# A change to a kernel

A Trainium2 kernel in raw Bass. Each change is traced through the code before it is run; then its result is given, and at the end why.

## The inputs

From the reference program:

~~~python
kernel_name = 'mk_perceiver_d1_seqx_r8_88a35f'
~~~

The reference program's inputs, by name, type and shape:

~~~text
x: float32 [16, 64, 256]
ctx_2048: float32 [16, 128, 256]
itok_BxS_0_1023: int32 [16, 64]
L0_xattn_W_kvc: float32 [256, 64]
L0_xattn_W_dq: float32 [256, 96]
L0_xattn_W_uq: float32 [96, 2048]
L0_xattn_W_qr: float32 [96, 1024]
L0_xattn_W_uk: float32 [64, 2048]
L0_xattn_W_kr: float32 [64, 64]
L0_xattn_W_uv: float32 [64, 2048]
L0_xattn_W_o: float32 [2048, 256]
L0_attn_W_qkv: float32 [768, 256]
L0_attn_b_qkv: float32 [768]
L0_attn_W_out: float32 [256, 256]
L0_attn_b_out: float32 [256]
L0_ffn_router_w: float32 [256, 64]
L0_ffn_router_bias: float32 [64]
L0_ffn_wg: float32 [64, 256, 64]
L0_ffn_wu: float32 [64, 256, 64]
L0_ffn_wd: float32 [64, 64, 256]
L0_ffn_swg: float32 [2, 256, 256]
L0_ffn_swu: float32 [2, 256, 256]
L0_ffn_swd: float32 [2, 256, 256]
~~~

## The kernel

This version passes the check below. Parts that the changes do not touch are left out, as marked.

~~~python
from contextlib import ExitStack
import concourse.bass as bass
from concourse import mybir
ALU = mybir.AluOpType
ACT = mybir.ActivationFunctionType
F32 = mybir.dt.float32
BF16 = mybir.dt.bfloat16
I32 = mybir.dt.int32
U32 = mybir.dt.uint32
AX = mybir.AxisListType
P = 128
NB, LQ, D = 16, 64, 256
LK = 128
N = NB * LQ
NT = N // P
BT = P // LQ
DC = D // P
H, HD = 16, 128
KVC, QC, R = 64, 96, 64
HALF = R // 2
LOOKBACK = 8
XSCALE = float((HD + R) ** -0.5)
HPAIR = H // 2
SD = D // H
ASCALE = float(SD ** -0.5)
NEG = -1e30
EPS = 1e-5
E, F, TOPK = 64, 64, 4
NSH, HS = 2, 256
CAP = P
SLOTS = N * TOPK
NBLK = (SLOTS + E * (CAP - 1)) // CAP
QB = 4
QBUF = 4
NQ = -(-NBLK // (QB * QBUF)) * QBUF
NBLK = NQ * QB
WROW = 2 * DC * F + D // 2
GB = 4
SUB_STEPS = 2
GATE_STEPS = SUB_STEPS + 4 + 2 * TOPK
LATE = 8
ORDER = [("x", 1), ("y", 18), ("b", 1), ("x", 2), ("a", 0), ("x", 3), ("b", 2), ("x", 4), ("a", 0.5),
         ("b", 3), ("e", 4), ("x", 5), ("x", 6), ("x", 7), ("a", 1), ("e", 0), ("x", 8), ("a", 2), ("s", 0),
         ("a", 3), ("x", 9), ("s", 1), ("b", 4), ("x", 10), ("e", 1), ("s", 2), ("x", 11), ("b", 5),
         ("b", 6), ("a", 4), ("x", 12), ("s", 3), ("a", 4.5), ("x", 12.5), ("x", 14), ("e", 2),
         ("x", 13), ("a", 4.7), ("a", 5), ("e", 5), ("b", 7), ("x", 16), ("b", 7.5), ("x", 15), ("b", 9),
         ("e", 3), ("a", 6), ("x", 17)]
E_FIRST = 4
E_LAST = 6
PICKS = 12
WAVES = 12
def build(nc, x, ctx, seg, w_kvc, w_dq, w_uqT, w_qr, w_ukuvT, w_kr, w_o, w_qkv_T, b_qk, b_v,
          w_out_T, b_out, router_w, router_b, w_exp, swg, swu, swd, rope_k, rope_q, out, xs, ys):
    stack = ExitStack()
    with stack:
        def sb(name, shape, dt=F32):
            return stack.enter_context(nc.sbuf_tensor(name, shape, dt))
        def sem(name):
            return stack.enter_context(nc.semaphore(name))
        x_sb = sb("x_sb", [P, NT, D])
# ... lines 61 to 74 left out
        QN = sb("QN", [P, H, KVC + R])
        QN_flat = QN[:, :, :].rearrange("p a b -> p (a b)")
        QT = sb("QT", [P, BT, H, LQ])
        QT_flat = QT[:, :, :, :].rearrange("p a b c -> p (a b c)")
        xpT = sb("xpT", [P, BT, HPAIR, P])
# ... lines 80 to 94 left out
        neg_mask = sb("neg_mask", [P, NT, LK], BF16)
        key_iota = sb("key_iota", [P, LK])
        seg_f = sb("seg_f", [P, NT])
        e_iota = sb("e_iota", [P, E])
        half_neg = sb("half_neg", [P, 1])
        stats = sb("stats", [P, 3, 6])
        held = sb("held", [P, 1])
        mv = sb("mv", [P, 3, 2])
        rstd = sb("rstd", [P, 3, 2])
        rn = sb("rn", [P, D])
        rnT = sb("rnT", [P, DC, P])
        xn = sb("xn", [P, D])
        xnT = sb("xnT", [P, DC, P])
        ctxT = sb("ctxT", [P, DC, BT, LK])
        qcT = sb("qcT", [QC, P])
        KK = sb("KK", [P, BT, LK])
        kr_a = sb("kr_a", [P, BT * LK])
        kr_b = sb("kr_b", [P, BT * LK])
        kv_nat = sb("kv_nat", [P, BT, KVC + 1])
# ... lines 114 to 117 left out
        ON = sb("ON", [P, BT, HPAIR, KVC])
        OT = sb("OT", [P, H // 4, 2, BT, LQ])
# ... lines 120 to 145 left out
        GW = 512 * DC
# ... lines 147 to 170 left out
        ZW = 2048
# ... lines 172 to 179 left out
        ps = stack.enter_context(nc.psum_tensor("ps", [P, 8, 512], F32))
        def bank(b):
            return ps[:, b, :]
# ... lines 183 to 190 left out
        ld_x, ld_ctx, ld_w1, ld_w2, ld_small, ld_late, st_out = (sem(n) for n in (
            "ld_x", "ld_ctx", "ld_w1", "ld_w2", "ld_small", "ld_late", "st_out"))
# ... lines 193 to 205 left out
        S = {n: sem(n) for n in names}
        def done(eng, name, t):
            if isinstance(t, int) and t < 0:
                return
            eng.wait_ge(S[name], t + 1)
        ZEROS = NBLK * CAP * D // P // ZW
        def g_not_first(g):
            return not isinstance(g, int) or g >= QBUF
# ... lines 214 to 216 left out
        def form_uqk(g):
            bk = bank(4 + g)
            return ([(bk[0:QC, j * KVC:(j + 1) * KVC], st_uqT[:, 4 * g + j, :], st_kuvT[:, 0, 4 * g + j, :])
                     for j in range(4)],
                    uqk_sb[:, 4 * g:4 * g + 4, :], bk[0:QC, 0:4 * KVC].rearrange("p (h n) -> p h n", h=4))
        def form_uvo(g):
            bk = bank(5 + g % 3)
            return ([(bk[(j // 2) * KVC:(j // 2 + 1) * KVC, (j % 2) * D:(j % 2 + 1) * D],
                      st_kuvT[:, 1, 4 * g + j, :], w_o_sb[:, 4 * g + j, :]) for j in range(4)],
                    uvo_sb[:, g, :, :], bk.rearrange("p (r d) -> p r d", r=2))
        SETUP = 8
        block = stack.enter_context(nc.Block())
        def interleave(steps, t_x, t_a, t_b):
            tiles = {"x": t_x, "y": t_a, "a": t_a, "b": t_b}
            for kind, what in ORDER:
                if kind == "e":
                    first = t_a is not None
                    if t_x is None and kind in steps and first == (what < E_FIRST):
                        steps[kind](what)
                elif kind == "s":
                    if t_a is None and kind in steps and t_x == 0:
                        steps[kind](what)
                elif tiles[kind] is not None and (kind, what) in steps:
                    steps[(kind, what)](tiles[kind])
        def run_tiles(eng, steps):
            interleave(steps, 0, None, None)
            interleave(steps, 1, 0, None)
            with eng.Fori(2, NT) as t:
                interleave(steps, t, t - 1, t - 2)
            interleave(steps, None, NT - 1, NT - 2)
            interleave(steps, None, None, NT - 1)
        def halves(buf):
            return buf[:, 0:GW], buf[:, GW:2 * GW], buf[:, 2 * GW:3 * GW].rearrange("p (n d) -> p n d", d=D)
        def run_quads(eng, step):
            for g in range(QBUF):
                step(g, g, 0)
            with eng.Fori(1, NQ // QBUF - 1) as i:
                for k in range(QBUF):
                    step(QBUF * i + k, k, i)
            for g in range(NQ - QBUF, NQ):
                step(g, g % QBUF, g // QBUF)
        def shared_hidden(eng, ops, u):
            k = u % 2
            done(eng, "f_silu", u)
            done(eng, "f_hT_pe", u - 2)
            done(eng, "f_hid", u - 1)
            ops.tensor_tensor(hid[:, k, :], silu[:, k, :], bank(2), ALU.mult).then_inc(S["f_hid"], 1)
        def shared_result(eng, ops, u):
            done(eng, "f_y_pe", u)
            done(eng, "f_acc", u - 1)
            ops.tensor_tensor(x_sb[:, u, :], x_sb[:, u, :], bank(3)[:, 0:D],
                              ALU.add).then_inc(S["f_acc"], 1)
        @block.sync
        def _(sp):
# ... lines 271 to 273 left out
            sp.dma_start(w_qr_sb[:, :], w_qr).then_inc(ld_w1, 16)
            sp.dma_start(st_kuvT[:, 1, :, :], w_ukuvT[:, 1, :, :]).then_inc(ld_late, 16)
            sp.dma_start(w_o_sb, w_o.rearrange("(h p) d -> p h d", p=HD)).then_inc(ld_late, 16)
            sp.dma_start(w_qkvT[:, :, :], w_qkv_T).then_inc(ld_late, 16)
            sp.dma_start(w_outT[:, :, :], w_out_T).then_inc(ld_late, 16)
            sp.dma_start(bqk_sb[:, :], b_qk).then_inc(ld_late, 16)
            sp.dma_start(bv_sb[:, :], b_v.rearrange("(o d) -> o d", o=1).to_broadcast([P, D])).then_inc(ld_late, 16)
            sp.dma_start(bout_sb[:, :], b_out.rearrange("(o d) -> o d", o=1).to_broadcast([P, D])).then_inc(ld_late, 16)
            sp.dma_start(x_sb[:, 1:, :], xr[:, 1:, :]).then_inc(ld_late, 16)
            sp.dma_start(rb_sb[:, :], router_b.rearrange("(o e) -> o e", o=1).to_broadcast([P, E])).then_inc(ld_r, 16)
            sp.dma_start(rw_sb[:, :, :], router_w.rearrange("(p c) e -> p c e", c=DC)).then_inc(ld_r, 16)
            def load_ctx(t):
                done(sp, "x_ctxT_pe", t - 1)
                sp.dma_start(ctx_sb[:, :, :], ctxr[t]).then_inc(ld_ctx, 16)
# ... lines 288 to 302 left out
            def load_tokens(g, k):
                if g_not_first(g):
                    done(sp, "q_xT_pe", g - QBUF)
                sp.dma_start(x_blk[k].rearrange("p (j d) -> p j d", j=QB),
                             xs.rearrange("(g j p) d -> g p j d", j=QB, p=P)[g]).then_inc(ld_tok[k], 16)
# ... lines 308 to 324 left out
            for t in range(NT):
                done(sp, "combined", TOPK * t + TOPK - 1)
                sp.dma_start(outr[:, t, :], x_sb[:, t, :]).then_inc(st_out, 16)
            sp.wait_ge(st_out, 16 * NT)
        @block.gpsimd
        def _(pool):
# ... lines 331 to 334 left out
            g.memset(causal[:, :, :], 0.0).then_inc(zeroed, 1)
            g.memset(half_neg[:, :], -0.5).then_inc(zeroed, 1)
            g.memset(kv_nat[:, :, KVC:KVC + 1], 1.0).then_inc(consts, 1)
            g.memset(v_nat[:, :, :, :], 0.0).then_inc(consts, 1)
# ... lines 339 to 346 left out
            g.iota(part_iota[:, :], pattern=[[0, 1]], base=0, channel_multiplier=1,
                   allow_small_or_imprecise_dtypes=True).then_inc(consts, 1)
            pool.wait_ge(zeroed, 6)
            pool.wait_ge(consts, 7)
            g.tensor_scalar(e_scaled[:, :], e_iota[:, :], 1.0 / CAP, None, ALU.mult).then_inc(consts, 1)
            g.affine_select(out=tri[:, :], in_=ones_b[:, :], compare_op=ALU.is_ge, fill=0.0,
                            base=-1, pattern=[[1, P]], channel_multiplier=-1).then_inc(consts, 1)
# ... lines 354 to 360 left out
                            fill=NEG, base=0, pattern=[[-LQ, BT], [-1, LQ]],
                            channel_multiplier=1).then_inc(consts, 1)
            g.affine_select(out=head_of[:, :], in_=ones_f[:, 0:P // SD], compare_op=ALU.is_ge,
                            fill=0.0, base=0, pattern=[[-SD, P // SD]],
                            channel_multiplier=1).then_inc(mask_step, 1)
            pool.wait_ge(mask_step, 1)
            g.affine_select(out=head_of[:, :], in_=head_of[:, :], compare_op=ALU.is_ge,
                            fill=0.0, base=SD - 1, pattern=[[SD, P // SD]],
                            channel_multiplier=-1).then_inc(consts, 1)
            def x_rstd(t):
                done(pool, "x_veps", t)
                g.tensor_tensor(rstd[:, 0, 1:2], rstd[:, 0, 0:1], half_neg[:, :], ALU.pow).then_inc(S["x_rstd"], 1)
            def x_qn(t):
                done(pool, "x_sin0", t)
                hh = H // 2
                g.tensor_tensor(QN[:, 0:hh, KVC:], QN[:, 0:hh, KVC:], rt_b[:, 0:hh, :], ALU.add).then_inc(S["x_qn0"], 1)
            def a_rstd(t):
                done(pool, "a_veps", t)
                g.tensor_tensor(rstd[:, 1, 1:2], rstd[:, 1, 0:1], half_neg[:, :], ALU.pow).then_inc(S["a_rstd"], 1)
            def a_qbd(t):
                done(pool, "a_q", t)
                done(pool, "a_s_pe", t - 1)
                for b in range(BT):
                    for c in range(DC):
                        last = g.tensor_tensor(
                            qbd[:, b, c, :, :],
                            qT[:, c, b * LQ:(b + 1) * LQ].unsqueeze(1).to_broadcast([P, P // SD, LQ]),
                            head_of[:, :].unsqueeze(2).to_broadcast([P, P // SD, LQ]), ALU.mult)
                        last.then_inc(S["a_qbd"], 1)
            def a_resb(t):
                done(pool, "x_res", t)
                done(pool, "a_stat", t)
                done(pool, "a_norm", t)
                if isinstance(t, int) and t == 0:
                    pool.wait_ge(ld_late, 16 * LATE)
                g.tensor_tensor(x_sb[:, t, :], x_sb[:, t, :], bout_sb[:, :], ALU.add).then_inc(S["a_resb"], 1)
            def r_rstd(t):
                pool.wait_ge(S["r_pick"], PICKS * t + 3)
                g.tensor_tensor(rstd[:, 2, 1:2], rstd[:, 2, 0:1], half_neg[:, :], ALU.pow).then_inc(S["r_rstd"], 1)
            def r_scatter(t):
                pool.wait_ge(zero_done, 16 * ZEROS)
                pool.wait_ge(S["r_slot"], WAVES * t + WAVES)
                g.tensor_tensor(held_p[:, 0:1], half_neg[:, :], half_neg[:, :], ALU.mult)
                for j in range(TOPK):
                    g.indirect_dma_start(
                        out=xs, out_offset=bass.IndirectOffsetOnAxis(ap=slot_now[:, j:j + 1], axis=0),
                        in_=rn[:, :], in_offset=None).then_inc(scattered, 16)
            run_tiles(pool, {("b", 3): r_rstd, ("b", 9): r_scatter, ("x", 1): x_rstd, ("x", 8): x_qn,
                             ("a", 0): a_rstd, ("a", 2): a_qbd, ("a", 3): a_resb})
            def store_quad(gq, k, _):
                done(pool, "q_y", gq)
                pool.dma_start(ys.rearrange("(g j p) d -> g p j d", j=QB, p=P)[gq],
                               y_blk[k].rearrange("p (j d) -> p j d", j=QB)).then_inc(st_y[k], 16)
            run_quads(pool, store_quad)
            for k in range(QBUF):
                pool.wait_ge(st_y[k], 16 * (NQ // QBUF))
            for n in range(TOPK * NT):
                t, j = divmod(n, TOPK)
# ... lines 419 to 423 left out
        def _(dve):
            v = nc.vector
            def turned_key_weights():
                dve.wait_ge(ld_w2, 48)
                v.tensor_scalar(w_kr_rot[:, 0:HALF], w_kr_sb[:, HALF:R], -1.0, None, ALU.mult).then_inc(masks, 1)
                v.tensor_copy(w_kr_rot[:, HALF:R], w_kr_sb[:, 0:HALF]).then_inc(masks, 1)
            def band_masks():
# ... lines 431 to 438 left out
                v.tensor_tensor(dist, key_iota[:, :].unsqueeze(1).to_broadcast([P, NT, LK]),
                                seg_f[:, :].unsqueeze(2).to_broadcast([P, NT, LK]), ALU.subtract).then_inc(masks, 1)
                dve.wait_ge(masks, 4)
                v.tensor_scalar(dist2, dist, 0.0, NEG, ALU.is_gt, ALU.mult).then_inc(masks, 1)
                v.tensor_scalar(dist, dist, float(-LOOKBACK), NEG, ALU.is_lt, ALU.mult).then_inc(masks, 1)
                dve.wait_ge(masks, 6)
                v.tensor_tensor(neg_mask[:, :, :], dist, dist2, ALU.add).then_inc(masks, 1)
                dve.wait_ge(masks, 7)
            def keep(n, formed):
                _, dst, src = formed
                dve.wait_ge(su_pe, n + 1)
                v.tensor_copy(dst, src).then_inc(su_ev, 1)
            def s_uvo(g):
                keep(4 + g, form_uvo(g))
                if g == 3:
                    v.memset(zeros, 0.0).then_inc(su_ev, 1)
            def norm_stats(t, k, pre, before):
                if before:
                    done(dve, before, t)
                elif isinstance(t, int):
                    dve.wait_ge(*((ld_x, 16) if t == 0 else (ld_late, 16 * LATE)))
                v.memset(held[:, :], 0.0)
                v.bn_stats(stats[:, k, :], x_sb[:, t, :]).then_inc(S[pre + "_stat"], 1)
                done(dve, pre + "_stat", t)
                v.memset(held[:, :], 0.0)
                v.bn_aggr(mv[:, k, :], stats[:, k, :]).then_inc(S[pre + "_aggr"], 1)
                done(dve, pre + "_aggr", t)
                v.tensor_scalar(rstd[:, k, 0:1], mv[:, k, 1:2], EPS, None, ALU.add).then_inc(S[pre + "_veps"], 1)
            def norm_apply(t, k, pre, dst, reader):
                done(dve, pre + "_rstd", t)
                done(dve, reader, t - 1)
                v.tensor_scalar(dst[:, :], x_sb[:, t, :], mv[:, k, 0:1], rstd[:, k, 1:2],
                                ALU.subtract, ALU.mult).then_inc(S[pre + "_norm"], 1)
            def x_norm(t):
                norm_stats(t, 0, "x", None)
                norm_apply(t, 0, "x", xn, "x_nT_pe")
                if isinstance(t, int) and t == 0:
                    turned_key_weights()
            def x_nT(t):
                done(dve, "x_nT_pe", t)
                done(dve, "x_qcT_pe", t - 1)
                v.tensor_copy(xnT[:, :, :], bank(1)[:, 0:DC * P].rearrange("p (c n) -> p c n", c=DC)).then_inc(S["x_nT"], 1)
            def x_qcT(t):
                done(dve, "x_qcT_pe", t)
                done(dve, "x_qr_pe", t - 1)
                v.tensor_copy(qcT[:, :], bank(3)[0:QC, 0:P]).then_inc(S["x_qcT"], 1)
            def x_kr(t):
# ... lines 486 to 488 left out
                v.tensor_tensor(kr_a[KVC:P, :], bank(0)[KVC:P, 0:BT * LK], rope_k_sb[KVC:P, 0, :], ALU.mult)
                v.tensor_tensor(kr_b[KVC:P, :], bank(0)[KVC:P, BT * LK:2 * BT * LK], rope_k_sb[KVC:P, 1, :], ALU.mult).then_inc(S["x_krb"], 1)
                done(dve, "x_krb", t)
                done(dve, "x_s1_pe", t - 1)
                v.tensor_tensor(KK[KVC:P, :, :], kr_a[KVC:P, :].rearrange("p (b k) -> p b k", b=BT),
                                kr_b[KVC:P, :].rearrange("p (b k) -> p b k", b=BT), ALU.add).then_inc(S["x_kr"], 1)
                if isinstance(t, int) and t == 0:
                    for g in range(4):
                        keep(g, form_uqk(g))
                    band_masks()
            def x_rope(t):
# ... lines 500 to 512 left out
                done(dve, "x_sin1", t)
                v.tensor_tensor(QN[:, hh:, KVC:], QN[:, hh:, KVC:], rt_b[:, hh:, :], ALU.add).then_inc(S["x_qn1"], 1)
            def x_soft(t, b):
                s = ps[:, 2 * b:2 * b + 2, :].rearrange("p a (h k) -> p (a h) k", k=LK)
                done(dve, f"x_s{b}_pe", t)
                v.tensor_reduce(x_max[:, b, :], s, AX.X, ALU.max).then_inc(S[f"x_mx{b}"], 1)
                done(dve, f"x_mx{b}", t)
                done(dve, f"x_ph{b}_pe", t - 1)
                v.tensor_tensor(xp[:, b, :, :], s, x_max[:, b, :].unsqueeze(2).to_broadcast([P, HPAIR, LK]),
                                ALU.subtract).then_inc(S[f"x_sub{b}"], 1)
            def x_ph(t, b):
                done(dve, f"x_ph{b}_pe", t)
                done(dve, f"x_o{b}_pe", t - 1)
                v.tensor_copy(xpT[:, b, 4:8, :], bank((0, 2)[b]).rearrange("p (h n) -> p h n", h=4)).then_inc(S[f"x_ph{b}"], 1)
            def x_on(t, b):
                banks = ((1, 4), (3, 0))[b]
                done(dve, f"x_o{b}_pe", t)
                for n, k in enumerate(banks):
                    o = bank(k)[:, 0:4 * (KVC + 1)].rearrange("p (h c) -> p h c", h=4)
                    v.reciprocal(x_rec[:, b, 4 * n:4 * n + 4], o[:, :, KVC]).then_inc(S[f"x_rec{b}"], 1)
                dve.wait_ge(S[f"x_rec{b}"], 2 * t + 2)
                done(dve, f"x_ot{b}_pe", t - 1)
                for n, k in enumerate(banks):
                    o = bank(k)[:, 0:4 * (KVC + 1)].rearrange("p (h c) -> p h c", h=4)
                    last = v.tensor_tensor(ON[:, b, 4 * n:4 * n + 4, :], o[:, :, 0:KVC],
                                           x_rec[:, b, 4 * n:4 * n + 4].unsqueeze(2).to_broadcast([P, 4, KVC]), ALU.mult)
                last.then_inc(S[f"x_on{b}"], 1)
            def x_res(t):
                done(dve, "x_y_pe", t)
                done(dve, "x_norm", t)
                v.tensor_tensor(x_sb[:, t, :], x_sb[:, t, :], bank(4)[:, 0:D], ALU.add).then_inc(S["x_res"], 1)
            def a_stats(t):
                norm_stats(t, 1, "a", "x_res")
            def a_norm(t):
                norm_apply(t, 1, "a", an, "a_nT_pe")
            def a_nT(t):
                done(dve, "a_nT_pe", t)
                done(dve, "a_v_pe", t - 1)
                v.tensor_copy(anT[:, :, :], bank(5)[:, 0:DC * P].rearrange("p (c n) -> p c n", c=DC)).then_inc(S["a_nT"], 1)
            def a_v(t):
                done(dve, "a_v_pe", t)
                done(dve, "a_o_pe", t - 1)
                for b in range(BT):
                    rows = slice(LQ * b, LQ * b + LQ)
                    last = v.tensor_tensor(v_nat[rows, :, b, 0:2 * SD],
                                           bank(7)[rows, 0:D].rearrange("p (h d) -> p h d", h=HPAIR),
                                           bv_sb[rows, :].rearrange("p (h d) -> p h d", h=HPAIR), ALU.add)
                last.then_inc(S["a_v"], 1)
            def a_soft(t):
                s = ps[:, 5:7, :].rearrange("p b (h k) -> p b h k", k=LQ)
                done(dve, "a_s_pe", t)
                v.tensor_reduce(a_max[:, :, :], s, AX.X, ALU.max).then_inc(S["a_mx"], 1)
                done(dve, "a_mx", t)
                done(dve, "a_ph_pe", t - 1)
                for b in range(BT):
                    last = v.tensor_tensor(ap[:, :, b, :], s[:, b, :, :],
                                           a_max[:, b, :].unsqueeze(2).to_broadcast([P, HPAIR, LQ]), ALU.subtract)
                last.then_inc(S["a_sub"], 1)
# ... lines 571 to 584 left out
            def a_res(t):
                done(dve, "a_y_pe", t)
                done(dve, "a_resb", t)
                v.tensor_tensor(x_sb[:, t, :], x_sb[:, t, :], bank(6)[:, 0:D], ALU.add).then_inc(S["a_res"], 1)
            def r_norm(t):
                def step(n, ins):
                    ins.then_inc(S["r_pick"], 1)
                    dve.wait_ge(S["r_pick"], PICKS * t + n)
# ... lines 593 to 602 left out
                v.tensor_scalar(rn[:, :], x_sb[:, t, :], mv[:, 2, 0:1], rstd[:, 2, 1:2],
                                ALU.subtract, ALU.mult).then_inc(S["r_pick"], 1)
            def r_choose(t):
                def step(n, ins):
                    ins.then_inc(S["r_pick"], 1)
                    dve.wait_ge(S["r_pick"], PICKS * t + n)
# ... lines 609 to 627 left out
                def wave(n, *ins):
                    ins[-1].then_inc(S["r_slot"], 1)
                    dve.wait_ge(S["r_slot"], WAVES * t + n)
# ... lines 631 to 662 left out
            def e_beat(u):
                shared_hidden(dve, v, u)
                if u >= 2:
                    shared_result(dve, v, u - 2)
# ... lines 667 to 676 left out
            def link(ins):
                steps[0] += 1
                ins.then_inc(route, 1)
                dve.wait_ge(route, steps[0])
            def over_e(a):
                return a.unsqueeze(2).to_broadcast([P, NT, E])
# ... lines 683 to 701 left out
            def quad(g, k, i):
                done(dve, "q_silu", g)
                done(dve, "q_hT_pe", g - 1)
                up = bank(2).rearrange("p (j w f) -> p j w f", j=QB, w=2)[:, :, 1, :]
                v.tensor_tensor(hid_q, sil_q.unsqueeze(2).to_broadcast([P, QB, 2, F]),
                                up.unsqueeze(2).to_broadcast([P, QB, 2, F]), ALU.mult).then_inc(S["q_hid"], 1)
                if not (isinstance(g, int) and g < 1):
                    y_copy(g - 1, (k - 1) % QBUF, i if k else i - 1)
                done(dve, "q_hT_pe", g)
                done(dve, "q_down_pe", g - 1)
                v.tensor_copy(hT_q, bank(3)).then_inc(S["q_hT"], 1)
            def y_copy(g, k, i):
                done(dve, "q_down_pe", g)
                if g_not_first(g):
                    dve.wait_ge(st_y[k], 16 * i)
                v.tensor_copy(y_blk[k].rearrange("p (j h n) -> p h j n", j=QB, h=2),
                              ps[:, 4:6, :].rearrange("p h (j n) -> p h j n", j=QB)).then_inc(S["q_y"], 1)
            run_quads(dve, quad)
            y_copy(NQ - 1, QBUF - 1, NQ // QBUF - 1)
            for n in range(TOPK * NT):
# ... lines 722 to 724 left out
                v.scalar_tensor_tensor(x_sb[:, t, :], y_got[:, n % GB, :], gate_j[:, j, t:t + 1], x_sb[:, t, :],
                                       ALU.mult, ALU.add).then_inc(S["combined"], 1)
        @block.scalar
        def _(act):
# ... lines 729 to 736 left out
            def x_ctxT(t):
                done(act, "x_ctxT_pe", t)
                done(act, "x_kvT_pe", t - 1)
                s.copy(ctxT[:, :, :, :], bank(0).rearrange("p (c b k) -> p c b k", c=DC, b=BT)).then_inc(S["x_ctxT"], 1)
            def x_kvT(t):
                done(act, "x_kvT_pe", t)
                done(act, "x_s1_pe", t - 1)
                s.copy(KK[0:KVC, :, :], bank(2)[0:KVC, 0:BT * LK].rearrange("p (b k) -> p b k", b=BT)).then_inc(S["x_kvT"], 1)
            def x_kvn(t):
                done(act, "x_kvn_pe", t)
                done(act, "x_o1_pe", t - 1)
                if isinstance(t, int) and t == 0:
                    act.wait_ge(consts, 14)
                s.copy(kv_nat[:, :, 0:KVC], bank(1)[:, 0:BT * KVC].rearrange("p (b c) -> p b c", b=BT)).then_inc(S["x_kvn"], 1)
            def x_q(t):
                done(act, "x_q_pe", t)
                done(act, "x_qt_pe3", t - 1)
                s.copy(QN[:, :, 0:KVC], ps[:, 2:4, :].rearrange("p a (h c) -> p (a h) c", c=KVC)).then_inc(S["x_q"], 1)
            def x_qt(t):
                for g in range(4):
                    done(act, f"x_qt_pe{g}", t)
                    if g == 0:
                        done(act, "x_s1_pe", t - 1)
                    s.copy(QT[:, :, 4 * g:4 * g + 4, :],
                           bank(1 + g).rearrange("p (h b q) -> p b h q", h=4, b=BT)).then_inc(S[f"x_qt{g}"], 1)
            def x_exp(t, b):
                done(act, f"x_sub{b}", t)
                s.activation(xp[:, b, :, :], xp[:, b, :, :], ACT.Exp, scale=XSCALE).then_inc(S[f"x_exp{b}"], 1)
            def x_pl(t, b):
                done(act, f"x_pl{b}_pe", t)
                done(act, f"x_o{b}_pe", t - 1)
                s.copy(xpT[:, b, 0:4, :], bank((4, 0)[b]).rearrange("p (h n) -> p h n", h=4)).then_inc(S[f"x_pl{b}"], 1)
            def x_ot(t, b):
                done(act, f"x_ot{b}_pe", t)
                done(act, "x_y_pe", t - 1)
                s.copy(OT[:, :, :, b, :], bank((1, 2)[b]).rearrange("p (k r q) -> p k r q", k=H // 4, r=2)).then_inc(S[f"x_ot{b}"], 1)
            def a_qk(t):
                done(act, "a_qk_pe", t)
                if not isinstance(t, int) or t > 0:
                    act.wait_ge(S["a_qbd"], 4 * t)
                q = bank(6).rearrange("p (c n) -> p c n", c=2 * DC)
                for c in range(DC):
                    last = s.activation(qT[:, c, :], q[:, c, :], ACT.Identity, bias=bqk_sb[:, c:c + 1])
                last.then_inc(S["a_q"], 1)
                done(act, "a_s_pe", t - 1)
                for c in range(DC):
                    last = s.activation(kT[:, c, :], q[:, DC + c, :], ACT.Identity, bias=bqk_sb[:, DC + c:DC + c + 1])
                last.then_inc(S["a_k"], 1)
            def a_exp(t):
                done(act, "a_sub", t)
                s.activation(ap[:, :, :, :], ap[:, :, :, :], ACT.Exp, scale=ASCALE).then_inc(S["a_exp"], 1)
            def a_pl(t):
                done(act, "a_pl_pe", t)
                done(act, "a_o_pe", t - 1)
                s.copy(apT[:, 0:4, :], bank(7).rearrange("p (h n) -> p h n", h=4)).then_inc(S["a_pl"], 1)
                done(act, "a_ph_pe", t)
                s.copy(apT[:, 4:8, :], bank(5).rearrange("p (h n) -> p h n", h=4)).then_inc(S["a_ph"], 1)
            def a_ot(t):
                done(act, "a_ot_pe", t)
                done(act, "a_y_pe", t - 1)
                s.copy(aOT[:, :, :, :], bank(5)[:, 0:2 * P].rearrange("p (b r q) -> p r b q", b=BT, r=2)).then_inc(S["a_ot"], 1)
            def r_T(t):
                done(act, "r_T_pe", t)
                done(act, "r_l_pe", t - 1)
                src = bank(7)[:, 0:D].rearrange("p (c n) -> p c n", c=DC)
                s.copy(rnT[:, :, :], src).then_inc(S["r_T"], 1)
                s.copy(xT[:, :, t, :], src).then_inc(S["r_T"], 1)
            def turned(u):
                done(act, "f_hT_pe", u)
                done(act, "f_y_pe", u - 2)
                s.copy(hidT[:, u % 2, :], bank(4)).then_inc(S["f_hT"], 1)
            def e_beat(u):
                done(act, "f_gu_pe", u)
                done(act, "f_hid", u - 2)
                s.activation(silu[:, u % 2, :], bank(u % 2), ACT.Silu).then_inc(S["f_silu"], 1)
                if u > 0:
                    turned(u - 1)
# ... lines 814 to 826 left out
            def xT_copy(g):
                done(act, "q_xT_pe", g)
                done(act, "q_up_pe", g - 1)
                s.copy(xT_q.rearrange("p (a n) -> p a n", a=2), ps[:, 0:2, :]).then_inc(S["q_xT"], 1)
            def quad(g, k, i):
                done(act, "q_up_pe", g)
                done(act, "q_hid", g - 1)
                gate = bank(2).rearrange("p (j w f) -> p j w f", j=QB, w=2)[:, :, 0, :]
                s.activation(sil_q, gate, ACT.Silu).then_inc(S["q_silu"], 1)
                if not (isinstance(g, int) and g == NQ - 1):
                    xT_copy(g + 1)
# ... lines 838 to 840 left out
        def _(pe):
            m = nc.tensor
            pe.wait_ge(consts, 14)
            def tr(dst, src):
                return m.transpose(dst, src, ident[0:src.shape[0], 0:src.shape[0]])
            def form(formed):
                for dst, a, b in formed[0]:
                    last = m.matmul(dst, a, b, start=True, stop=True)
                last.then_inc(su_pe, 1)
            def s_uvo(g):
                if g == 0:
                    pe.wait_ge(ld_late, 16 * LATE)
                    pe.wait_ge(su_ev, 4)
                if g == 3:
                    pe.wait_ge(su_ev, 5)
                form(form_uvo(g))
            def x_ctxT(t):
                pe.wait_ge(ld_ctx, 16 * t + 16)
                done(pe, "x_on1", t - 1)
                for c in range(DC):
                    for b in range(BT):
                        last = tr(bank(0)[:, (c * BT + b) * P:(c * BT + b + 1) * P], ctx_sb[:, b, c * P:(c + 1) * P])
                last.then_inc(S["x_ctxT_pe"], 1)
            def x_nT(t):
                done(pe, "x_norm", t)
                done(pe, "x_ot0", t - 1)
                for c in range(DC):
                    last = tr(bank(1)[:, c * P:(c + 1) * P], xn[:, c * P:(c + 1) * P])
                last.then_inc(S["x_nT_pe"], 1)
            def x_kvT(t):
                done(pe, "x_ctxT", t)
                if isinstance(t, int) and t == 0:
                    pe.wait_ge(ld_w2, 48)
                    pe.wait_ge(masks, 2)
                done(pe, "x_ot1", t - 1)
                for c in range(DC):
                    last = m.matmul(bank(2)[0:KVC, 0:BT * LK], w_kvc_sb[:, c, :], ctxT[:, c, :, :],
                                    start=(c == 0), stop=(c == DC - 1))
                last.then_inc(S["x_kvT_pe"], 1)
            def x_qcT(t):
                done(pe, "x_nT", t)
                done(pe, "x_on1", t - 1)
                for c in range(DC):
                    last = m.matmul(bank(3)[0:QC, 0:P], w_dq_sb[:, c, :], xnT[:, c, :],
                                    start=(c == 0), stop=(c == DC - 1))
                last.then_inc(S["x_qcT_pe"], 1)
            def x_kr(t):
                m.matmul(bank(0)[KVC:P, 0:BT * LK], w_kr_sb[:, :], KK[0:KVC, :, :], start=True, stop=True)
                m.matmul(bank(0)[KVC:P, BT * LK:2 * BT * LK], w_kr_rot[:, :], KK[0:KVC, :, :],
                         start=True, stop=True).then_inc(S["x_kr_pe"], 1)
            def x_kvn(t):
                done(pe, "x_kvT", t)
                for b in range(BT):
                    last = m.matmul(bank(1)[:, b * KVC:(b + 1) * KVC], KK[0:KVC, b, :], ident[0:KVC, 0:KVC],
                                    start=True, stop=True)
                last.then_inc(S["x_kvn_pe"], 1)
            def x_q(t):
                done(pe, "x_qcT", t)
                if isinstance(t, int) and t == 0:
                    pe.wait_ge(ld_w1, 48)
                    for g in range(4):
                        form(form_uqk(g))
                    pe.wait_ge(su_ev, 4)
                for n in range(2):
                    last = m.matmul(bank(2 + n), qcT[:, :], uqk_sb[:, 8 * n:8 * n + 8, :], start=True, stop=True)
                last.then_inc(S["x_q_pe"], 1)
            def x_qr(t):
                done(pe, "x_krb", t)
                done(pe, "x_res", t - 1)
                for n, k in enumerate((4, 0)):
                    last = m.matmul(bank(k), qcT[:, :], w_qr_sb[:, 512 * n:512 * n + 512], start=True, stop=True)
                last.then_inc(S["x_qr_pe"], 1)
            def x_qt(t):
                done(pe, "x_q", t)
                done(pe, "x_kvn", t)
                for g in range(4):
                    if g % 2 == 0:
                        done(pe, f"x_qn{g // 2}", t)
                    for h in range(4):
                        last = tr(bank(1 + g)[:, h * P:(h + 1) * P], QN[:, 4 * g + h, :])
                    last.then_inc(S[f"x_qt_pe{g}"], 1)
            def x_s(t, b):
# ... lines 923 to 926 left out
                for a in range(2):
# ... lines 928 to 932 left out
                        m.matmul(bank(2 * b + a)[:, h * LK:(h + 1) * LK],
                                 QT[:, b, 2 * p:2 * p + 2, :], KK[:, b, :], start=(h == 0), stop=False,
                                 skip_group_check=True)
                    last = m.matmul(bank(2 * b + a), pick[:, b, :, :],
                                    neg_mask[:, t, :].unsqueeze(1).to_broadcast([P, 4, LK]),
                                    start=False, stop=True, skip_group_check=True)
                last.then_inc(S[f"x_s{b}_pe"], 1)
            def x_p(t, b):
                done(pe, f"x_exp{b}", t)
                if b == 1:
                    done(pe, "x_ph0", t)
                lo, hi = ((4, 0), (0, 2))[b]
                for name, k, p0 in ((f"x_pl{b}_pe", lo, 0), (f"x_ph{b}_pe", hi, 4)):
                    for h in range(4):
                        last = tr(bank(k)[:, h * P:(h + 1) * P], xp[:, b, p0 + h, :])
                    last.then_inc(S[name], 1)
            def x_o(t, b):
                done(pe, f"x_pl{b}", t)
                done(pe, f"x_ph{b}", t)
                w = KVC + 1
                for n, k in enumerate(((1, 4), (3, 0))[b]):
                    for h in range(4):
                        last = m.matmul(bank(k)[:, h * w:(h + 1) * w], xpT[:, b, 4 * n + h, :], kv_nat[:, b, :],
                                        start=True, stop=True)
                last.then_inc(S[f"x_o{b}_pe"], 1)
            def x_ot(t, b):
                done(pe, f"x_on{b}", t)
                for k in range(H // 4):
                    last = tr(bank((1, 2)[b])[:, k * P:(k + 1) * P], ON[:, b, 2 * k:2 * k + 2, :])
                last.then_inc(S[f"x_ot{b}_pe"], 1)
            def x_y(t):
                done(pe, "x_ot0", t)
                done(pe, "x_ot1", t)
                if isinstance(t, int) and t == 0:
                    pe.wait_ge(su_ev, SETUP)
                for n in range(H // 2):
                    k, par = n // 2, n % 2
                    last = m.matmul(bank(4)[:, 0:D], OT[:, k, par, :, :], uvo_sb[:, k, par, :],
                                    start=(n == 0), stop=(n == H // 2 - 1))
                last.then_inc(S["x_y_pe"], 1)
            def a_nT(t):
                done(pe, "a_norm", t)
                done(pe, "a_ot", t - 1)
                for c in range(DC):
                    last = tr(bank(5)[:, c * P:(c + 1) * P], an[:, c * P:(c + 1) * P])
                last.then_inc(S["a_nT_pe"], 1)
            def a_qk(t):
                done(pe, "a_nT", t)
                done(pe, "a_res", t - 1)
                for n in range(2 * DC):
                    for c in range(DC):
                        last = m.matmul(bank(6)[:, n * P:(n + 1) * P], w_qkvT[:, c, n * P:(n + 1) * P],
                                        anT[:, c, :], start=(c == 0), stop=(c == DC - 1))
                last.then_inc(S["a_qk_pe"], 1)
            def a_v(t):
                done(pe, "a_on", t - 1)
                for c in range(DC):
                    last = m.matmul(bank(7)[:, 0:D], anT[:, c, :], w_qkvT[:, c, 2 * D:3 * D],
                                    start=(c == 0), stop=(c == DC - 1))
                last.then_inc(S["a_v_pe"], 1)
# ... lines 993 to 1005 left out
            def a_p(t):
                done(pe, "a_exp", t)
                done(pe, "a_v", t)
                if not isinstance(t, int) or t > 0:
                    pe.wait_ge(S["r_pick"], PICKS * (t - 1) + 6)
                for name, k, p0 in (("a_pl_pe", 7, 0), ("a_ph_pe", 5, 4)):
                    for h in range(4):
                        last = tr(bank(k)[:, h * P:(h + 1) * P], ap[:, p0 + h, :, :])
                    last.then_inc(S[name], 1)
            def a_o(t):
                done(pe, "a_pl", t)
                done(pe, "a_ph", t)
                if not isinstance(t, int) or t > 0:
                    pe.wait_ge(S["r_slot"], WAVES * (t - 1) + 1)
                w = BT * (2 * SD + 1)
                for p in range(HPAIR):
                    last = m.matmul(bank(6 + p // 4)[:, (p % 4) * P:(p % 4) * P + w], apT[:, p, :], v_nat[:, p, :, :],
                                    start=True, stop=True)
                last.then_inc(S["a_o_pe"], 1)
            def a_ot(t):
                done(pe, "a_on", t)
                for b in range(BT):
                    last = tr(bank(5)[:, b * P:(b + 1) * P], aON[:, b, :, :])
                last.then_inc(S["a_ot_pe"], 1)
            def a_y(t):
                done(pe, "a_ot", t)
                for par in range(2):
                    last = m.matmul(bank(6)[:, 0:D], aOT[:, par, :, :], w_outT[:, par, :],
                                    start=(par == 0), stop=(par == 1))
                last.then_inc(S["a_y_pe"], 1)
            def r_T(t):
                pe.wait_ge(S["r_pick"], PICKS * t + 4)
                done(pe, "a_v", t + 1) if not (isinstance(t, int) and t == NT - 1) else None
                pe.wait_ge(ld_r, 32)
                odd_even = rn[:, :].rearrange("p (n c) -> p c n", c=DC)
                for c in range(DC):
                    last = tr(bank(7)[:, c * P:(c + 1) * P], odd_even[:, c, :])
                last.then_inc(S["r_T_pe"], 1)
            def r_l(t):
                pe.wait_ge(S["r_T"], 2 * t + 2)
                for c in range(DC):
                    last = m.matmul(bank(7)[:, D:D + E], rnT[:, c, :], rw_sb[:, c, :],
                                    start=(c == 0), stop=(c == DC - 1))
                last.then_inc(S["r_l_pe"], 1)
# ... lines 1050 to 1063 left out
            def down_products(u):
                done(pe, "f_hT", u)
                done(pe, "f_acc", u - 1)
                _, _, down = halves(shared)
                for n in range(4):
                    last = m.matmul(bank(3)[:, 0:D], hidT[:, u % 2, n * P:(n + 1) * P], down[:, n, :],
                                    start=(n == 0), stop=(n == 3))
                last.then_inc(S["f_y_pe"], 1)
            def turn_hidden(u):
                done(pe, "f_hid", u)
                done(pe, "f_hT", u - 1)
                for n in range(4):
                    last = tr(bank(4)[:, n * P:(n + 1) * P], hid[:, u % 2, n * P:(n + 1) * P])
                last.then_inc(S["f_hT_pe"], 1)
            def e_beat(u):
                up_products(u)
                if u >= 2:
                    down_products(u - 2)
                if u >= 1:
                    turn_hidden(u - 1)
            def r_rank(t):
                pe.wait_ge(S["r_pick"], PICKS * t + 12)
                done(pe, "a_res", t)
                m.matmul(bank(6)[:, 0:E], tri[:, :], chosen_now[:, :], start=True, stop=True)
                m.matmul(bank(6)[:, E:2 * E], ones_b[:, :], chosen_now[:, :],
                         start=True, stop=True).then_inc(S["r_rank_pe"], 1)
# ... lines 1090 to 1106 left out
            def turn_tokens(g, k, i):
                pe.wait_ge(ld_tok[k], 16 * (i + 1))
                done(pe, "q_xT", g - 1)
                for j in range(QB):
                    tokens = x_blk[k][:, j * D:(j + 1) * D].rearrange("p (n c) -> p c n", c=DC)
                    for c in range(DC):
                        n = DC * j + c
                        last = tr(bank(n // 4)[:, (n % 4) * P:(n % 4 + 1) * P], tokens[:, c, :])
                last.then_inc(S["q_xT_pe"], 1)
            def up_blocks(g, k, i):
                pe.wait_ge(ld_exp[k], 16 * QB * (i + 1))
                done(pe, "q_xT", g)
                done(pe, "q_hid", g - 1)
                for j in range(QB):
                    for c in range(DC):
                        last = m.matmul(bank(2)[:, j * P:(j + 1) * P], xT_q[:, (DC * j + c) * P:(DC * j + c + 1) * P],
                                        w_blk[:, k, j, c * P:(c + 1) * P], start=(c == 0), stop=(c == DC - 1))
                last.then_inc(S["q_up_pe"], 1)
            def down_blocks(g, k):
                done(pe, "q_hT", g)
                done(pe, "q_y", g - 1)
                for j in range(QB):
                    for h in range(2):
                        rows = slice(F * h, F * h + F)
                        last = m.matmul(bank(4 + h)[:, j * P:(j + 1) * P],
                                        hT_q[rows, j * P:(j + 1) * P], w_blk[rows, k, j, 2 * DC * F:],
                                        start=True, stop=True)
                last.then_inc(S["q_down_pe"], 1)
            def turn_block_hidden(g):
                done(pe, "q_hid", g)
                done(pe, "q_hT", g - 1)
                for j in range(QB):
                    last = tr(bank(3)[:, j * P:(j + 1) * P], hid_q[:, j, :, :])
                last.then_inc(S["q_hT_pe"], 1)
            def quad(g, k, i):
                up_blocks(g, k, i)
                if not (isinstance(g, int) and g == NQ - 1):
                    turn_tokens(g + 1, (k + 1) % QBUF, i if k < QBUF - 1 else i + 1)
                if not (isinstance(g, int) and g < 1):
                    down_blocks(g - 1, (k - 1) % QBUF)
                turn_block_hidden(g)
# ... lines 1148 to 1153 left out
def rope_tables():
    import numpy as np
    inv = (1.0 / np.float32(10000.0) ** (np.arange(HALF, dtype=np.float32) / np.float32(HALF))).astype(np.float32)
    ang = np.arange(LK, dtype=np.float32)[:, None] * inv
    cos = np.concatenate([np.cos(ang)] * 2, axis=1).astype(np.float32)
    sin = np.concatenate([np.sin(ang)] * 2, axis=1).astype(np.float32)
    keys = np.stack([np.tile(cos.T, (1, BT)), np.tile(sin.T, (1, BT))], axis=1)
    signed = np.concatenate([-sin[:, :HALF], sin[:, HALF:]], axis=1)
    latents = np.stack([np.tile(cos[:LQ], (BT, 1)), np.tile(signed[:LQ], (BT, 1))], axis=1)
    return np.ascontiguousarray(keys), np.ascontiguousarray(latents)
def expert_rows(wg, wu, wd):
    import numpy as np
    ins = np.concatenate([wg.reshape(E, P, DC, F), wu.reshape(E, P, DC, F)], axis=3).reshape(E, P, 2 * DC * F)
    down = wd.reshape(E, F, 2, D // 2).transpose(0, 2, 1, 3).reshape(E, P, D // 2)
    return np.ascontiguousarray(np.concatenate([ins, down], axis=2))
# ... lines 1169 to 1187 left out
def kernel(**inputs):
# ... lines 1189 to 1194 left out
    for name, a in laid_out(inputs).items():
        a = _np.ascontiguousarray(a)
        arrays[f"in_{name}_dram"] = a
        args.append(nc.dram_tensor(f"in_{name}_dram", a.shape, _mybir.dt.from_np(a.dtype), kind="ExternalInput").ap())
    out = nc.dram_tensor("out_0_dram", (NB, LQ, D), _mybir.dt.float32, kind="ExternalOutput").ap()
    rows = [nc.dram_tensor(name, (NBLK * CAP, D), _mybir.dt.float32, kind="Internal").ap()
# ... lines 1201 to 1205 left out
~~~

## The check

Each version is built for the chip and then run in the instruction-level simulator with its race detector on. The run must end, and the outputs must be finite and agree with the reference within bounds. A version can fail by a data race, a semaphore race, a deadlock, NaN or inf, wrong values, a read of memory that it has not written, or a refusal by the build. The simulator fills memory that was never written with NaN and refuses most reads of bytes that still belong to an earlier tile.

## Change 1, to the kernel above

~~~diff
--- before.py
+++ after.py
@@ -42,7 +42,7 @@
 ORDER = [("x", 1), ("y", 18), ("b", 1), ("x", 2), ("a", 0), ("x", 3), ("b", 2), ("x", 4), ("a", 0.5),
          ("b", 3), ("e", 4), ("x", 5), ("x", 6), ("x", 7), ("a", 1), ("e", 0), ("x", 8), ("a", 2), ("s", 0),
          ("a", 3), ("x", 9), ("s", 1), ("b", 4), ("x", 10), ("e", 1), ("s", 2), ("x", 11), ("b", 5),
-         ("b", 6), ("a", 4), ("x", 12), ("s", 3), ("a", 4.5), ("x", 12.5), ("x", 14), ("e", 2),
+         ("b", 6), ("a", 4), ("x", 12.5), ("x", 12), ("s", 3), ("a", 4.5), ("x", 14), ("e", 2),
          ("x", 13), ("a", 4.7), ("a", 5), ("e", 5), ("b", 7), ("x", 16), ("b", 7.5), ("x", 15), ("b", 9),
          ("e", 3), ("a", 6), ("x", 17)]
 E_FIRST = 4
@@ -101,6 +101,9 @@
         held = sb("held", [P, 1])
         mv = sb("mv", [P, 3, 2])
         rstd = sb("rstd", [P, 3, 2])
+        x_stats = sb("x_stats", [P, NT, 6])
+        x_mv = sb("x_mv", [P, NT, 2])
+        x_rs = sb("x_rs", [P, NT, 2])
         rn = sb("rn", [P, D])
         rnT = sb("rnT", [P, DC, P])
         xn = sb("xn", [P, D])
@@ -367,9 +370,13 @@
             g.affine_select(out=head_of[:, :], in_=head_of[:, :], compare_op=ALU.is_ge,
                             fill=0.0, base=SD - 1, pattern=[[SD, P // SD]],
                             channel_multiplier=-1).then_inc(consts, 1)
-            def x_rstd(t):
-                done(pool, "x_veps", t)
-                g.tensor_tensor(rstd[:, 0, 1:2], rstd[:, 0, 0:1], half_neg[:, :], ALU.pow).then_inc(S["x_rstd"], 1)
+            def x_rstds(n):
+                if n > 1:
+                    return
+                ts = slice(0, 1) if n == 0 else slice(1, NT)
+                done(pool, "x_veps", n)
+                g.tensor_tensor(x_rs[:, ts, 1], x_rs[:, ts, 0],
+                                half_neg[:, :].to_broadcast([P, ts.stop - ts.start]), ALU.pow).then_inc(S["x_rstd"], 1)
             def x_qn(t):
                 done(pool, "x_sin0", t)
                 hh = H // 2
@@ -405,7 +412,7 @@
                     g.indirect_dma_start(
                         out=xs, out_offset=bass.IndirectOffsetOnAxis(ap=slot_now[:, j:j + 1], axis=0),
                         in_=rn[:, :], in_offset=None).then_inc(scattered, 16)
-            run_tiles(pool, {("b", 3): r_rstd, ("b", 9): r_scatter, ("x", 1): x_rstd, ("x", 8): x_qn,
+            run_tiles(pool, {("b", 3): r_rstd, ("b", 9): r_scatter, "s": x_rstds, ("x", 8): x_qn,
                              ("a", 0): a_rstd, ("a", 2): a_qbd, ("a", 3): a_resb})
             def store_quad(gq, k, _):
                 done(pool, "q_y", gq)
@@ -449,14 +456,13 @@
                 dve.wait_ge(su_pe, n + 1)
                 v.tensor_copy(dst, src).then_inc(su_ev, 1)
             def s_uvo(g):
+                if g == 1:
+                    x_stats_of(1)
                 keep(4 + g, form_uvo(g))
                 if g == 3:
                     v.memset(zeros, 0.0).then_inc(su_ev, 1)
             def norm_stats(t, k, pre, before):
-                if before:
-                    done(dve, before, t)
-                elif isinstance(t, int):
-                    dve.wait_ge(*((ld_x, 16) if t == 0 else (ld_late, 16 * LATE)))
+                done(dve, before, t)
                 v.memset(held[:, :], 0.0)
                 v.bn_stats(stats[:, k, :], x_sb[:, t, :]).then_inc(S[pre + "_stat"], 1)
                 done(dve, pre + "_stat", t)
@@ -469,9 +475,27 @@
                 done(dve, reader, t - 1)
                 v.tensor_scalar(dst[:, :], x_sb[:, t, :], mv[:, k, 0:1], rstd[:, k, 1:2],
                                 ALU.subtract, ALU.mult).then_inc(S[pre + "_norm"], 1)
+            def x_stats_of(n):
+                tiles = [0] if n == 0 else list(range(1, NT))
+                ts = slice(tiles[0], tiles[-1] + 1)
+                dve.wait_ge(*((ld_x, 16) if n == 0 else (ld_late, 16 * LATE)))
+                for t in tiles:
+                    last = v.bn_stats(x_stats[:, t, :], x_sb[:, t, :])
+                last.then_inc(S["x_stat"], 1)
+                done(dve, "x_stat", n)
+                v.memset(held[:, :], 0.0)
+                for t in tiles:
+                    last = v.bn_aggr(x_mv[:, t, :], x_stats[:, t, :])
+                last.then_inc(S["x_aggr"], 1)
+                done(dve, "x_aggr", n)
+                v.tensor_scalar(x_rs[:, ts, 0], x_mv[:, ts, 1], EPS, None, ALU.add).then_inc(S["x_veps"], 1)
             def x_norm(t):
-                norm_stats(t, 0, "x", None)
-                norm_apply(t, 0, "x", xn, "x_nT_pe")
+                if isinstance(t, int) and t == 0:
+                    x_stats_of(0)
+                dve.wait_ge(S["x_rstd"], 1 if isinstance(t, int) and t == 0 else 2)
+                done(dve, "x_nT_pe", t - 1)
+                v.tensor_scalar(xn[:, :], x_sb[:, t, :], x_mv[:, t, 0:1], x_rs[:, t, 1:2],
+                                ALU.subtract, ALU.mult).then_inc(S["x_norm"], 1)
                 if isinstance(t, int) and t == 0:
                     turned_key_weights()
             def x_nT(t):
@@ -523,9 +547,9 @@
             def x_ph(t, b):
                 done(dve, f"x_ph{b}_pe", t)
                 done(dve, f"x_o{b}_pe", t - 1)
-                v.tensor_copy(xpT[:, b, 4:8, :], bank((0, 2)[b]).rearrange("p (h n) -> p h n", h=4)).then_inc(S[f"x_ph{b}"], 1)
+                v.tensor_copy(xpT[:, b, 4:8, :], bank((0, 3)[b]).rearrange("p (h n) -> p h n", h=4)).then_inc(S[f"x_ph{b}"], 1)
             def x_on(t, b):
-                banks = ((1, 4), (3, 0))[b]
+                banks = ((1, 4), (0, 2))[b]
                 done(dve, f"x_o{b}_pe", t)
                 for n, k in enumerate(banks):
                     o = bank(k)[:, 0:4 * (KVC + 1)].rearrange("p (h c) -> p h c", h=4)
@@ -765,11 +789,11 @@
             def x_pl(t, b):
                 done(act, f"x_pl{b}_pe", t)
                 done(act, f"x_o{b}_pe", t - 1)
-                s.copy(xpT[:, b, 0:4, :], bank((4, 0)[b]).rearrange("p (h n) -> p h n", h=4)).then_inc(S[f"x_pl{b}"], 1)
+                s.copy(xpT[:, b, 0:4, :], bank((4, 2)[b]).rearrange("p (h n) -> p h n", h=4)).then_inc(S[f"x_pl{b}"], 1)
             def x_ot(t, b):
                 done(act, f"x_ot{b}_pe", t)
                 done(act, "x_y_pe", t - 1)
-                s.copy(OT[:, :, :, b, :], bank((1, 2)[b]).rearrange("p (k r q) -> p k r q", k=H // 4, r=2)).then_inc(S[f"x_ot{b}"], 1)
+                s.copy(OT[:, :, :, b, :], bank((1, 3)[b]).rearrange("p (k r q) -> p k r q", k=H // 4, r=2)).then_inc(S[f"x_ot{b}"], 1)
             def a_qk(t):
                 done(act, "a_qk_pe", t)
                 if not isinstance(t, int) or t > 0:
@@ -872,14 +896,14 @@
                 if isinstance(t, int) and t == 0:
                     pe.wait_ge(ld_w2, 48)
                     pe.wait_ge(masks, 2)
-                done(pe, "x_ot1", t - 1)
+                done(pe, "x_on1", t - 1)
                 for c in range(DC):
                     last = m.matmul(bank(2)[0:KVC, 0:BT * LK], w_kvc_sb[:, c, :], ctxT[:, c, :, :],
                                     start=(c == 0), stop=(c == DC - 1))
                 last.then_inc(S["x_kvT_pe"], 1)
             def x_qcT(t):
                 done(pe, "x_nT", t)
-                done(pe, "x_on1", t - 1)
+                done(pe, "x_ot1", t - 1)
                 for c in range(DC):
                     last = m.matmul(bank(3)[0:QC, 0:P], w_dq_sb[:, c, :], xnT[:, c, :],
                                     start=(c == 0), stop=(c == DC - 1))
@@ -939,9 +963,7 @@
                 last.then_inc(S[f"x_s{b}_pe"], 1)
             def x_p(t, b):
                 done(pe, f"x_exp{b}", t)
-                if b == 1:
-                    done(pe, "x_ph0", t)
-                lo, hi = ((4, 0), (0, 2))[b]
+                lo, hi = ((4, 0), (2, 3))[b]
                 for name, k, p0 in ((f"x_pl{b}_pe", lo, 0), (f"x_ph{b}_pe", hi, 4)):
                     for h in range(4):
                         last = tr(bank(k)[:, h * P:(h + 1) * P], xp[:, b, p0 + h, :])
@@ -950,7 +972,7 @@
                 done(pe, f"x_pl{b}", t)
                 done(pe, f"x_ph{b}", t)
                 w = KVC + 1
-                for n, k in enumerate(((1, 4), (3, 0))[b]):
+                for n, k in enumerate(((1, 4), (0, 2))[b]):
                     for h in range(4):
                         last = m.matmul(bank(k)[:, h * w:(h + 1) * w], xpT[:, b, 4 * n + h, :], kv_nat[:, b, :],
                                         start=True, stop=True)
@@ -958,7 +980,7 @@
             def x_ot(t, b):
                 done(pe, f"x_on{b}", t)
                 for k in range(H // 4):
-                    last = tr(bank((1, 2)[b])[:, k * P:(k + 1) * P], ON[:, b, 2 * k:2 * k + 2, :])
+                    last = tr(bank((1, 3)[b])[:, k * P:(k + 1) * P], ON[:, b, 2 * k:2 * k + 2, :])
                 last.then_inc(S[f"x_ot{b}_pe"], 1)
             def x_y(t):
                 done(pe, "x_ot0", t)
~~~

### Trace

1. The hunks in order.
 - `ORDER`: `("x", 12.5)` moves ahead of `("x", 12)`, and so ahead of `("s", 3)` and `("a", 4.5)`.
 - New SBUF tensors `x_stats`, `x_mv`, `x_rs`, with NT = 8: 48 + 16 + 16 floats, 320 bytes per partition.
 - Pool: `x_rstd(t)` becomes `x_rstds(n)`, acting for n = 0 and 1; semaphores `x_veps` and `x_rstd`.
 - Pool's table: `("x", 1): x_rstd` is dropped and `"s": x_rstds` is added.
 - DVE `s_uvo`: calls `x_stats_of(1)` at g = 1. `norm_stats` loses its load branch.
 - DVE: new `x_stats_of(n)`; `x_norm` reads `x_mv` and `x_rs` and waits on `x_rstd`.
 - `x_ph`, `x_on`, `x_pl`, `x_ot`, `x_p`, `x_o` for b = 1: pl bank 0 to 2, ph bank 2 to 3, o banks (3, 0) to (0, 2), ot bank 2 to 3.
 - PE `x_kvT` now waits `x_on1`, `x_qcT` waits `x_ot1`, and `x_p` loses its `x_ph0` wait.

2. The `ORDER` move. The step tables of DVE, ACT and PE are in left-out lines, so which function sits at 12 and 12.5 on those engines is not visible. Pool's table is printed and has neither key. This move is left undecided, and the rest rests on printed lines.

3. Bank 2 for b = 1. `x_p(t, 1)` waits `x_exp1`, ACT's exp waits `x_sub1`, and that subtraction is the last reader of score banks 2 and 3. So `lo, hi = (2, 3)` may be overwritten. `x_o(t, 1)` writes banks 0 and 2. Its wait `done(pe, f"x_pl{b}", t)` covers ACT's read of bank 2.

4. Bank 0 at `x_o(t, 1)`. It held ph0, read by DVE's `x_ph(t, 0)`. Is that read ordered before the new write? `x_o(t, 0)` waits `x_ph0`. If PE issues it before `x_o(t, 1)`, the read is covered. The PE order table is not printed, but `x_ph1` is also waited on, and the ScalarE/VectorE queues are strict FIFO. No fault is shown. The dropped `x_ph0` wait guarded pl1 in bank 0, and pl1 no longer goes there.

5. Bank 3 at `x_ot(t, 1)`. It held ph1, which `x_o(t, 1)` has already waited for through `x_ph1`; `x_ot` then waits `x_on1`. ACT reads bank 3 in its `x_ot` copy, matching `(1, 3)[b]`. DVE `x_on` reads (0, 2), matching PE. The four tables agree.

6. Next trip, say t = 3. `x_ctxT(3)` writes bank 0 after `x_on1` of tile 2, its last reader. `x_kvT(3)` writes bank 2 after `x_on1` of tile 2, also its last reader. `x_qcT(3)` writes bank 3 after `x_ot1` of tile 2, ACT's read. The exchanged waits follow the exchanged banks.

7. Statistics data. `x_stats_of(0)` waits `ld_x` 16, and `bn_stats` writes `x_stats[:, 0, :]`. The wait on `x_stat` 1 precedes `bn_aggr`; the wait on `x_aggr` 1 precedes the add that writes `x_rs[:, 0:1, 0]` and raises `x_veps` to 1. For n = 1, tiles 1 to 7 follow, with one increment on the last of each group and `x_veps` to 2. `x_mv` and `x_rs` are written before use under those names. The Pool operands are all in SBUF, which GpSimd may access.

8. Could tiles 1 to 7 be altered before their statistics? `x_sb[:, t, :]` changes first in `x_res`, then in `a_resb`. `x_stats_of(1)` runs in trip 0 through `s_uvo(1)`, while `x_res(1)` needs `x_norm(1)`, which is issued in the next trip. That closes on `dve.wait_ge(S["x_rstd"], ...2)`.

9. Pool's placement of `x_rstds`. In the first call, `interleave(steps, 0, None, None)`, the branch `elif kind == "s"` runs when `t_a is None` and `t_x == 0`. Both hold, so n = 0, 1, 2, 3 are called once each, with 2 and 3 returning at once. Later calls have t_a set or t_x not 0. The total is two increments of `x_rstd`, matching the waits 1 and 2.

10. Where in the Pool stream does n = 0 fall? `ORDER` reads `("x", 7), ("a", 1), ("e", 0), ("x", 8), ("a", 2), ("s", 0)`. Pool's keys are ("b", 3), ("b", 9), "s", ("x", 8), ("a", 0), ("a", 2), ("a", 3). In trip 0 the a and b tiles are None, so Pool's stream is `x_qn(0)`, then `x_rstds(0)`, then `x_rstds(1)`. Before the change ("x", 1) put the rstd ahead of `x_qn`.

11. What does `x_qn(0)` wait on? `done(pool, "x_sin0", t)` is `x_sin0 >= 1`. It then adds `rt_b[:, 0:hh, :]` into the rotary part of `QN`. The increment of `x_sin0` is in left-out lines (`x_rope` is partly left out). Could it arrive without the first norm? The rotary product is the query rope, and its source is PE's `x_qr`, which multiplies `qcT` by `w_qr_sb` into banks 4 and 0. `qcT` is DVE's copy after `x_qcT_pe`. PE's `x_qcT` waits `done(pe, "x_nT", t)`; DVE's `x_nT` waits `x_nT_pe`; PE's `x_nT` waits `done(pe, "x_norm", t)`.

12. What gives `x_norm` its first increment? In DVE's `x_norm(0)`, the line `dve.wait_ge(S["x_rstd"], 1 if isinstance(t, int) and t == 0 else 2)` comes before the tensor_scalar. The only increment of `x_rstd` is in Pool's `x_rstds`, which is behind `x_qn(0)` on the same instruction stream.

13. The cycle is therefore: Pool `x_qn(0)` holds for `x_sin0` 1. That needs query rope data, then `x_qr` on PE, `x_qcT`, `x_nT`, and DVE `x_norm(0)`. The last holds for `x_rstd` 1, which Pool issues only after `x_qn(0)`. Could Pool run `x_rstds(0)` ahead of the blocked wait? The Trainium skill's PSUM page says the GpSimdE queue is strict FIFO, and a semaphore wait stands in the stream ahead of the later instruction. There is no earlier increment of `x_rstd`, so nothing breaks the loop.

14. Does another Pool key rescue it? `a_rstd`, `a_qbd` and `a_resb` need t_a, which is None. The Pool instructions before `run_tiles` set up constants and cleared buffers, and none increments `x_rstd`. DVE's `x_stats_of(0)` completes and `x_veps` reaches 1, but Pool does not reach its wait for it.

15. Weighing. The bank renaming and the moved waits are consistent, and the statistics are sized and written correctly. The one fault is placement: "s" 0 comes after ("x", 8) on Pool. The one unseen link is the `x_sin0` increment, whose operands have to come from the query product. The stall is met in tile 0 on every schedule, before any output. The forecast is a deadlock.

Verdict before the run: it deadlocks (chance of passing: 4 in 100).

### Result

The version deadlocked.

~~~text
DeadlockException: Deadlock detected!
simulate(): machine quiescent with 24 timeline(s) still parked — deadlock:
  core 0 I-1844: parked on SemWait { wait: SyncWait { sync_type: semaphore, id: 146, ant_name: Some("x_kvT_pe"), wait_mode: sem_ge_imm, wait_value: Some(1), wait_reg: None }, receive_overhead_ns: 8 }
  core 0 I-2169: parked on SemWait { wait: SyncWait { sync_type: semaphore, id: 141, ant_name: Some("x_norm"), wait_mode: sem_ge_imm, wait_value: Some(1), wait_reg: None }, receive_overhead_ns: 29 }
  core 0 I-594: parked on SemWait { wait: SyncWait { sync_type: semaphore, id: 158, ant_name: Some("x_sin0"), wait_mode: sem_ge_imm, wait_value: Some(1), wait_reg: None }, receive_overhead_ns: 35 }
[cut]
~~~

## Trying a fix

Steps 10 to 13 found this fault. The third printed line is Pool's `x_qn(0)` held for `x_sin0` 1; the second is PE's `x_nT(0)` held for `x_norm` 1. ACT's held `x_kvT_pe` 1 likely follows from PE's stop. The rest of the 24 are cut.

~~~diff
--- before.py
+++ after.py
@@ -413,5 +413,7 @@
                         out=xs, out_offset=bass.IndirectOffsetOnAxis(ap=slot_now[:, j:j + 1], axis=0),
                         in_=rn[:, :], in_offset=None).then_inc(scattered, 16)
-            run_tiles(pool, {("b", 3): r_rstd, ("b", 9): r_scatter, "s": x_rstds, ("x", 8): x_qn,
+            x_rstds(0)
+            run_tiles(pool, {("b", 3): r_rstd, ("b", 9): r_scatter,
+                             "s": lambda n: x_rstds(n) if n > 0 else None, ("x", 8): x_qn,
                              ("a", 0): a_rstd, ("a", 2): a_qbd, ("a", 3): a_resb})
             def store_quad(gq, k, _):
~~~

Pool now raises `x_rstd` to 1 before it can meet `x_qn(0)`, so `x_norm(0)` can run. `x_rstds(1)` stays at ("s", 1), where DVE's `x_stats_of(1)` needs nothing from it, and the total remains two increments. DVE raises `x_veps` to 1 after `ld_x` alone. The remaining risk is the moved ("x", 12.5), whose steps are in left-out lines, and a bank hazard that the stall hid; the printed waits agree with the new banks. Chance of passing: 86 in 100.

The patched version passed the check.

The pass confirms that issuing `x_rstds(0)` ahead of `run_tiles` cures the stall; the patched version was not run on a chip. No added wait orders it: Pool meets the call where ("x", 1) stood in tile 0. `x_rstds(1)` stays at ("s", 1), so the batched statistics, the bank renaming and the `ORDER` move are all kept. The run did not test these alone. The try's link from `x_kvT_pe` to PE's stop was a guess at the left-out step tables. The printed lines tie that wait to the same stall: PE's `x_kvT(0)` waits for `masks` 2, and DVE raises it in `turned_key_weights()`, which `x_norm(0)` calls only after its wait on `x_rstd`.

## Why change 1 failed

The rule is the in-order stream of step 13: an engine's stream holds at a wait, so an increment behind that wait cannot release it. Before the change, `("x", 1): x_rstd` put Pool's increment ahead of `x_qn(0)` in the same stream, and that order alone kept the loop open.

A chip would hang too: the Trainium skill's page on debugging hangs names unsatisfiable semaphore waits as a cause. The failing version was not run on one.

The trace in hindsight. Steps 10, 12 and 13 decided it, and they hold. Step 11 inferred the producer of `x_sin0` from the left-out lines of `x_rope`; the message and the pass support the inference. Steps 2 and 4 left the unprinted step tables of DVE, ACT and PE open. The patched version keeps the `ORDER` move and the bank renaming, so those doubts end as far as the simulator sees. The trace did not follow the `x_kvT_pe` wait, and it named no second fault; the run showed none.

To carry over. When a per-tile step is moved to another key of a shared order list, write out that engine's stream for the first tile and check that no earlier wait in it depends, through the other engines, on the increment just moved later.
